# A change to a kernel

A Trainium2 kernel in Tile for eight cores. Each change is traced through the code before it is run; then its result is given, and at the end why.

## The inputs

From the reference program:

~~~python
kernel_name = 'mk_cond_resid_d2_seqx_r4_6ac598'
_drawn_inputs = setup_float32
def setup_float32(seed: int=0):
    np.random.seed(seed)
    _w = jnp.asarray
    def _rec_inputs():
        import jax
        import jax.numpy as jnp
        _rk = jax.random.key(0)
        x = 7.22e-05 + 1 * jax.random.normal(jax.random.fold_in(_rk, 1), (16, 256, 512), jnp.float32)
        _lenS = 256 - jax.random.randint(jax.random.fold_in(_rk, 7), (16,), 0, max(1, 256 // 4) + 1, jnp.int32)
        _lenS2 = 256 - jax.random.randint(jax.random.fold_in(_rk, 8), (16,), 0, max(1, 256 // 4) + 1, jnp.int32)
        cond_2048 = jax.random.bernoulli(jax.random.fold_in(_rk, 11), 0.5063, (16, 512)).astype(jnp.float32)
        return (x, cond_2048)
    x, cond_2048 = _rec_inputs()
    def _L0_cond_setup():
        import jax, jax.numpy as jnp
        import numpy as np
        NH = 8
        NEG = -1e+30
        key = jax.random.key(0)
        k1, k2, k3, k4 = jax.random.split(key, 4)
        B, D, T = (4, 256, 512)
        x = jax.random.normal(k1, (B, D, T), dtype=jnp.float32)
        mask = jax.random.randint(k2, (B, T), 0, 2).astype(jnp.float32)
        lim = float(np.sqrt(6.0 / (D + D)))
        Wq = jax.random.uniform(k3, (D, D), dtype=jnp.float32, minval=-lim, maxval=lim)
        Wo = jax.random.uniform(k4, (D, D), dtype=jnp.float32, minval=-lim, maxval=lim)
        return {'x': x, 'mask': mask, 'Wq': Wq, 'Wo': Wo}
    _L0_cond_all = _L0_cond_setup()
    _L0_cond_in = {k: v for k, v in _L0_cond_all.items() if k in ('Wq', 'Wo')}
    del _L0_cond_all
    def _L1_cond_setup():
        import jax, jax.numpy as jnp
        import numpy as np
        B, T, D = (16, 128, 512)
        key = jax.random.key(0)
        k0, k1, k2, k3 = jax.random.split(key, 4)
        scale = 1.0 / np.sqrt(D)
        return {'initial_state': jax.random.normal(k0, (B, D), jnp.float32), 'inputs': jax.random.normal(k1, (B, T, D), jnp.float32), 'W_ih': jax.random.normal(k2, (D, 3 * D), jnp.float32) * scale, 'W_hh': jax.random.normal(k3, (D, 3 * D), jnp.float32) * scale, 'b_ih': jnp.zeros((3 * D,), jnp.float32), 'b_hh': jnp.zeros((3 * D,), jnp.float32)}
    _L1_cond_all = _L1_cond_setup()
    _L1_cond_in = {k: v for k, v in _L1_cond_all.items() if k in ('W_ih', 'W_hh', 'b_ih', 'b_hh')}
    del _L1_cond_all
    return {'x': x, 'cond_2048': cond_2048, 'L0_cond_Wq': _L0_cond_in['Wq'], 'L0_cond_Wo': _L0_cond_in['Wo'], 'L1_cond_W_ih': _L1_cond_in['W_ih'], 'L1_cond_W_hh': _L1_cond_in['W_hh'], 'L1_cond_b_ih': _L1_cond_in['b_ih'], 'L1_cond_b_hh': _L1_cond_in['b_hh']}
def setup_float32(seed=0):
    import zlib
    import numpy as np
    out = dict(_drawn_inputs(seed))
    spreads = {'L1_cond_b_ih': (0.0, 0.1), 'L1_cond_b_hh': (0.0, 0.1)}
    factors = {}
    for name, (base, spread) in spreads.items():
        noise = np.random.default_rng([zlib.crc32(name.encode()), seed]).standard_normal(out[name].shape)
        drawn = base * np.exp(spread * noise) if base else spread * noise
        out[name] = jnp.asarray(drawn.astype(out[name].dtype))
    for name, factor in factors.items():
        out[name] = (out[name] * factor).astype(out[name].dtype)
    return out
def setup_inputs():
    return {k: jnp.asarray(v).astype(jnp.bfloat16) for k, v in setup_float32(0).items()}
~~~

## The kernel

This version passes the check below.

~~~python
import concourse.bass as bass
from concourse import mybir
BF = mybir.dt.bfloat16
F32 = mybir.dt.float32
I32 = mybir.dt.int32
AF = mybir.ActivationFunctionType
OP = mybir.AluOpType
AX = mybir.AxisListType
ET = mybir.EngineType
PSUM = bass.MemoryType.PSUM
L = 16
C = 16
N = 2 * C
J = 320
MID = J // 2
OFF = -500.0
SCALE = 32.0 ** -0.5
NEG = -1e30 / SCALE
SAFE = 1e26
TOL = 2.0 ** -5
GROUP = [list(range(8))]
GATES = {"r": 0, "z": 1, "n": 2}
ORDER = ("raa naa rba rab nab rbb nba nbb zaa zab ra rb zba zbb "
         "X Pra 1a 2a 1b 2b Pna ca ta Pza Prb Pnb ha cb "
         "tb 3a hb 4a 3b Pzb 4b")
PIECES = ((0, 4), (4, 4), (8, 2), (10, 2), (12, 2), (14, 2))
def input_shard_spec():
    ax = ("core_a", "core_b", "hbm")
    return {"x": (ax, None, None), "cond_2048": (ax, None)}
class K:
    pass
def kernel(tc, ins, outs):
    nc = tc.nc
    s = K()
    s.tc, s.nc, s.out = tc, nc, outs[0]
    x, cond = ins["x"], ins["cond_2048"]
    Wq, Wo = ins["L0_cond_Wq"], ins["L0_cond_Wo"]
    Wih, Whh = ins["L1_cond_W_ih"], ins["L1_cond_W_hh"]
    bih, bhh = ins["L1_cond_b_ih"], ins["L1_cond_b_hh"]
    with tc.tile_pool(name="const", bufs=1) as cp, tc.tile_pool(name="gw", bufs=3) as s.gw, \
            tc.tile_pool(name="pp", bufs=1, space=PSUM) as s.pp:
        s.cp = cp
        s.xn = cp.tile([128, 2, 2, 512], BF, name="xn")
        s.wqn = cp.tile([128, 2, 256], BF, name="wqn")
        s.won = cp.tile([128, 2, 256], BF, name="won")
        s.maskb = cp.tile([128, 2, 512], BF, name="maskb")
        s.condr = cp.tile([2, 512], BF, name="condr")
        s.wih = cp.tile([128, 4, 1536], BF, name="wih")
        s.whh = cp.tile([128, 4, 1536], BF, name="whh")
        s.brow = cp.tile([2, 1536], BF, name="brow")
        s.ident = cp.tile([128, 128], BF, name="ident")
        s.tri = cp.tile([128, 128], BF, name="tri")
        s.ones = cp.tile([128, 512], BF, name="ones")
        s.onesc = cp.tile([128, 1], F32, name="onesc")
        s.flag = cp.tile([1, 4], I32, name="flag")
        s.warm = cp.tile([1, 2], F32, name="warm")
        nc.sync.dma_start(out=s.wqn[:], in_=Wq[:, :].rearrange("(k p) d -> p k d", p=128))
        nc.scalar.dma_start(out=s.xn[:, 0], in_=x[0].rearrange("(k p) t -> p k t", p=128))
        nc.sync.dma_start(out=s.condr[:], in_=cond[:, :])
        nc.sync.dma_start(out=s.maskb[:], in_=cond[:, :].unsqueeze(0).broadcast_to([128, 2, 512]))
        nc.sync.dma_start(out=s.xn[:, 1], in_=x[1].rearrange("(k p) t -> p k t", p=128))
        nc.sync.dma_start(out=s.won[:], in_=Wo[:, :].rearrange("(k p) d -> p k d", p=128))
        nc.sync.dma_start(out=s.brow[0:1, :], in_=bih[:].unsqueeze(0))
        nc.sync.dma_start(out=s.brow[1:2, :], in_=bhh[:].unsqueeze(0))
        nc.sync.dma_start(out=s.wih[:], in_=Wih[:, :].rearrange("(k p) d -> p k d", p=128))
        nc.sync.dma_start(out=s.whh[:], in_=Whh[:, :].rearrange("(k p) d -> p k d", p=128))
        nc.vector.memset(s.ones[:], 1.0)
        nc.vector.memset(s.warm[:], 0.0)
        nc.scalar.activation(s.warm[:, 1:2], s.warm[:, 0:1], AF.Exp)
        nc.gpsimd.memset(s.ident[:], 0.0)
        nc.gpsimd.affine_select(out=s.ident[:], in_=s.ident[:], compare_op=OP.not_equal, fill=1.0, base=0,
                                pattern=[[-1, 128]], channel_multiplier=1)
        nc.gpsimd.affine_select(out=s.tri[:], in_=s.ones[:, 0:128], compare_op=OP.is_ge, fill=0.0, base=0,
                                pattern=[[1, 128]], channel_multiplier=-1)
        s.x1T = cp.tile([128, 4, L, 2, C], BF, name="x1T")
        s.xc = s.x1T[:].rearrange("p k l b c -> p k (l b c)")
        s.gi0 = [cp.tile([128, 4, 4, N], BF, name=f"gi0{a}") for a in range(3)]
        s.gi = cp.tile([128, L - 4, 12, N], BF, name="gi")
        s.wqT = cp.tile([128, 2, 256], BF, name="wqT")
        s.woT = cp.tile([128, 2, 256], BF, name="woT")
        s.V = cp.tile([128, 2, 4, 256], BF, name="V")
        s.bias = cp.tile([128, 12], F32, name="bias")
        s.bhn = cp.tile([128, 4, N], BF, name="bhn")
        s.mcol = cp.tile([128, 4, 2], BF, name="mcol")
        s.need = cp.tile([128, 1], F32, name="need")
        s.H = [cp.tile([128, 2, L, N], BF, name=f"H{i}") for i in range(2)]
        s.E = [[cp.tile([128, 2, 2, C + 1], BF, name=f"E{j}{i}") for i in range(2)] for j in range(3)]
        with tc.tile_pool(name="at", bufs=1) as s.ap, tc.tile_pool(name="aw", bufs=3) as s.aw, \
                tc.tile_pool(name="aps", bufs=6, space=PSUM) as s.sp:
            with tc.manual_schedule(engines={ET.PE, ET.DVE, ET.Activation}):
                attention(s)
        with tc.tile_pool(name="gt", bufs=1) as s.gp, tc.tile_pool(name="gps", bufs=1, space=PSUM) as s.gq:
            gru(s)
def total(s, v, dst):
    ps = s.gq.tile([1, 1], F32, name="psf", tag="pz0")
    s.nc.tensor.matmul(ps[:], v, s.onesc[:], start=True, stop=True)
    s.nc.vector.tensor_copy(dst, ps[:])
def load_flag(s, col):
    return s.nc.values_load(s.flag[0:1, col:col + 1], min_val=0, max_val=1024)
def project(s, ps, l0, l1, ms, bs=(0, 2)):
    o = ps.rearrange("p m (l b c) -> p m l b c", b=2, c=C)[:, :, :, bs[0]:bs[1], :]
    for j, m in enumerate(ms):
        for k in range(4):
            s.nc.tensor.matmul(o[:, j], s.wih[:, k, m * 128:(m + 1) * 128], s.x1T[:, k, l0:l1, bs[0]:bs[1], :],
                               start=k == 0, stop=k == 3)
def gates_of(s, l0, l1, m0, m1):
    a = m0 // 4
    return s.gi0[a][:, l0:l1, m0 - 4 * a:m1 - 4 * a, :] if l0 < 4 else s.gi[:, l0 - 4:l1 - 4, m0:m1, :]
def place(s, eng, ps, l0, l1, ms):
    n = len(ms)
    if eng == "act":
        for j, m in enumerate(ms):
            s.nc.scalar.activation(gates_of(s, l0, l1, m, m + 1)[:, :, 0, :], ps[:, j, :].rearrange("p (l n) -> p l n", n=N),
                                   AF.Identity, bias=s.bias[:, m:m + 1])
    else:
        s.nc.vector.tensor_tensor(gates_of(s, l0, l1, ms[0], ms[0] + n).rearrange("p l m n -> p m l n"),
                                  ps.rearrange("p m (l n) -> p m l n", n=N),
                                  s.bias[:, ms[0]:ms[0] + n].unsqueeze(2).unsqueeze(3).broadcast_to([128, n, l1 - l0, N]),
                                  op=OP.add)
def out_proj(s, ps, ctxT, b, h, part):
    nc = s.nc
    for i in range(2):
        t = slice((2 * h + i) * 128, (2 * h + i + 1) * 128)
        if part != 1:
            for dk in range(2):
                nc.tensor.matmul(ps[:, i, dk * 128:(dk + 1) * 128], s.xn[:, b, dk, t], s.ident[:],
                                 start=i == 0 and dk == 0, stop=False)
            nc.tensor.matmul(ps[:, i, :], ctxT[:, 0, t], s.woT[:, 0, :], start=False, stop=False)
        if part != 0:
            nc.tensor.matmul(ps[:, i, :], ctxT[:, 1, t], s.woT[:, 1, :], start=False, stop=i == 1)
def put_x1T(s, ps, b, h, engs):
    for i in range(2):
        f = s.nc.scalar.copy if engs[i] == "act" else s.nc.vector.tensor_copy
        f(s.x1T[:, 2 * h + i, :, b, :], ps[:, i, :].rearrange("p (c l) -> p l c", l=L))
def attention(s):
    tc, nc, ap, aw, pp, sp, V = s.tc, s.nc, s.ap, s.aw, s.pp, s.sp, s.V
    vec, act, pool, pe = nc.vector, nc.scalar, nc.gpsimd, nc.tensor
    big = lambda: sp.tile([128, 512], F32, name="s1")
    bank = lambda tag="mm": pp.tile([128, 512], F32, name="pu", tag=tag)
    copy = {"act": act.copy, "dve": vec.tensor_copy}
    jrow = ap.tile([128, 384], BF, name="jrow")
    jcol = ap.tile([128, 4], F32, name="jcol")
    mean = ap.tile([128, 1], BF, name="mean")
    Sel = ap.tile([128, 2, 4, 384], BF, name="Sel")
    SelT = [ap.tile([128, 3, 512], BF, name=f"SelT{b}") for b in range(2)]
    qc = [ap.tile([128, 2, 384], BF, name=f"qc{b}") for b in range(2)]
    Vc = [ap.tile([128, 2, 8, 33], BF, name=f"Vc{b}") for b in range(2)]
    V3 = [ap.tile([128, 4, 2, 33], BF, name=f"V3{b}") for b in range(2)]
    ctx = [ap.tile([128, 3, 256], BF, name=f"ctx{b}") for b in range(2)]
    vm = [ap.tile([128, 2], F32, name=f"vm{b}") for b in range(2)]
    off = [ap.tile([128, 512], BF, name=f"off{b}") for b in range(2)]
    ctxT = [ap.tile([128, 2, 512], BF, name=f"ctxT{b}") for b in range(2)]
    rcs = ap.tile([128, 2, 4, 3, 2, 1], F32, name="rcs")
    pool.iota(jrow[:, 0:J], pattern=[[1, J]], base=-MID, channel_multiplier=0, allow_small_or_imprecise_dtypes=True)
    pool.iota(jrow[:, J:384], pattern=[[1, 384 - J]], base=256 - MID, channel_multiplier=0, allow_small_or_imprecise_dtypes=True)
    pool.iota(jcol[:, 0:2], pattern=[[128, 2]], base=1, channel_multiplier=1, allow_small_or_imprecise_dtypes=True)
    for h in range(2):
        r = slice(64 * h, 64 * h + 64)
        pool.iota(jcol[r, 3:4], pattern=[[0, 1]], base=257, channel_multiplier=1, allow_small_or_imprecise_dtypes=True)
    pool.iota(jcol[:, 2:3], pattern=[[0, 1]], base=J - 127, channel_multiplier=1, allow_small_or_imprecise_dtypes=True)
    pool.memset(jcol[0:64, 2:3], -1000.0)
    pool.memset(mean[:], 1.0 / 512)
    pool.memset(s.onesc[:], 1.0)
    for b in range(2):
        pool.memset(V3[b][:], 0.0)
        pool.memset(ctx[b][0:64, 2, :], 0.0)
    wp = big()
    def warm(n, f=512):
        for _ in range(n):
            pe.matmul(wp[:, 0:f], s.ones[:, 0:128], s.ones[:, 0:f], start=True, stop=True)
    def select(b):
        for k in range(4):
            vec.tensor_scalar(Sel[:, b, k, :], jrow[:], rcol[:, k, b:b + 1], None, op0=OP.is_equal)
    def turn(src, dst, eng):
        pt = sp.tile([128, 2, 256], BF, name="pt", tag="s1")
        for dk in range(2):
            for ek in range(2):
                pe.transpose(pt[:, dk, ek * 128:(ek + 1) * 128], src[:, ek, dk * 128:(dk + 1) * 128], s.ident[:])
        copy[eng](dst[:], pt[:])
    def values(b, engs):
        for i in range(2):
            ps = big()
            for t in range(2):
                tb = 2 * i + t
                for dk in range(2):
                    pe.matmul(ps[:, 256 * t:256 * t + 256], s.xn[:, b, dk, tb * 128:(tb + 1) * 128], s.wqT[:, dk, :],
                              start=dk == 0, stop=dk == 1)
            copy[engs[i]](V[:, b, 2 * i:2 * i + 2, :], ps[:].rearrange("p (t e) -> p t e", t=2))
    def pack_q(b, e, eng):
        ps = big()
        for k in range(4):
            pe.matmul(ps[:, 0:384], V[:, b, k, 128 * e:128 * e + 128], Sel[:, b, k, :], start=k == 0, stop=k == 3)
        copy[eng](qc[b][:, e, :], ps[:, 0:384])
    def pack_v(b, eng):
        pt = sp.tile([128, 3, 256], BF, name="ptv", tag="s1")
        for jt in range(3):
            for e in range(2):
                pe.transpose(pt[:, jt, e * 128:(e + 1) * 128], qc[b][:, e, jt * 128:(jt + 1) * 128], s.ident[:])
        copy[eng](Vc[b][:, :, :, 0:32], pt[:, 0:2].rearrange("p t (h d) -> p t h d", h=8))
        v = pt[:, 2].rearrange("p (g q d) -> p g q d", q=2, d=32)
        for q in range(2):
            copy[eng](V3[b][64 * q:64 * q + 64, :, q, 0:32], v[64 * q:64 * q + 64, :, q, :])
    def mean_v(b):
        ps = big()
        for e in range(2):
            for k in range(4):
                pe.matmul(ps[:, e:e + 1], V[:, b, k, 128 * e:128 * e + 128], mean[:], start=k == 0, stop=k == 3)
        vec.tensor_copy(vm[b][:], ps[:, 0:2])
    def start():
        mc = s.mcol[:].rearrange("p (i k) b -> p i k b", i=2)
        for i in range(2):
            pool.memset(s.E[0][i][:], 0.0)
            for j in range(3):
                pool.tensor_copy(s.E[j][i][:, :, :, 0], mc[:, i])
    R = {}
    def ranks(b):
        r = R[b] = aw.tile([128, 512], F32, name="r")
        vec.tensor_tensor_scan(r[:], s.ones[:], s.maskb[:, b], 0.0, op0=OP.mult, op1=OP.add)
    def count(b):
        last = R[b][:, 511:512]
        for t in range(2):
            vec.tensor_tensor(Vc[b][:, t, :, 32:33], jcol[:, t:t + 1].unsqueeze(2).broadcast_to([128, 8, 1]),
                              last.unsqueeze(2).broadcast_to([128, 8, 1]), op=OP.is_le)
        for q in range(2):
            h = slice(64 * q, 64 * q + 64)
            vec.tensor_tensor(V3[b][h, :, q, 32:33], jcol[h, 3:4].unsqueeze(2).broadcast_to([64, 4, 1]),
                              last[h].unsqueeze(2).broadcast_to([64, 4, 1]), op=OP.is_le)
    def spread(b):
        pool.tensor_scalar(off[b][:], s.maskb[:, b], -1.0, 1.0, op0=OP.mult, op1=OP.add)
        r2 = aw.tile([128, 512], F32, name="r2")
        pool.tensor_tensor(r2[:], R[b][:], s.maskb[:, b], op=OP.mult)
        for jt in range(3):
            pool.tensor_scalar(SelT[b][:, jt, :], r2[:], jcol[:, jt:jt + 1], None, op0=OP.is_equal)
    P = {}
    def score(*us):
        todo = []
        for b, e, u in us:
            p = P[b, e, u] = aw.tile([128, 2, J], BF, name="P", bufs=10)
            for i in range(2):
                ps = big()
                todo.append((p[:, i, :], ps))
                if u == 0:
                    for q in range(2):
                        j = 32 * (2 * i + q)
                        pe.matmul(ps[64 * q:64 * q + 64, 0:J], qc[b][j:j + 32, e, 256:J], qc[b][j:j + 32, e, 0:J],
                                  start=True, stop=True, tile_position=(j, 64 * q))
                else:
                    j, kt = 64 * ((u - 1) // 2) + 32 * i, (u - 1) % 2
                    pe.matmul(ps[:, 0:J], qc[b][j:j + 32, e, kt * 128:(kt + 1) * 128], qc[b][j:j + 32, e, 0:J],
                              start=True, stop=True, tile_position=(j, 0))
        for p, ps in todo:
            act.activation(p, ps[:, 0:J], AF.Exp, scale=SCALE)
    starts = (0, 128, J - 128)
    def weigh(b, e, i):
        pc = pp.tile([128, 3, 2, 33], F32, name="pc", tag="mm" if i else "pc")
        g = 2 * e + i
        for t, o in enumerate(starts):
            pe.matmul(pc[:, t], P[b, e, 0][:, i, o:o + 128], V3[b][:, g], start=True, stop=False)
            for kt in range(2):
                for q in range(2):
                    pe.matmul(pc[:, t, q, :], P[b, e, 1 + 2 * i + kt][:, q, o:o + 128], Vc[b][:, kt, 2 * g + q, :],
                              start=False, stop=kt == 1 and q == 1)
        rc = rcs[:, b, g]
        vec.reciprocal(rc, pc[:, :, :, 32:33])
        o = ctx[b][:, :, 64 * g:64 * g + 64].rearrange("p t (q d) -> p t q d", q=2)
        for p, t in ((slice(0, 128), slice(0, 2)), (slice(64, 128), slice(2, 3))):
            n, m = p.stop - p.start, t.stop - t.start
            vec.tensor_tensor(o[p, t], pc[p, t, :, 0:32], rc[p, t].broadcast_to([n, m, 2, 32]), op=OP.mult)
    def unpack(b, e):
        o = big()
        for jt in range(3):
            pe.matmul(o[:], ctx[b][:, jt, e * 128:(e + 1) * 128], SelT[b][:, jt, :], start=jt == 0, stop=jt == 2)
        for c in (slice(0, 256), slice(256, 512)) if e else (slice(0, 512),):
            vec.scalar_tensor_tensor(ctxT[b][:, e, c], off[b][:, c], vm[b][:, e:e + 1], o[:, c], op0=OP.mult, op1=OP.add)
    def project_out(b, h, engs):
        o = big()[:].rearrange("p (i d) -> p i d", i=2)
        out_proj(s, o, ctxT[b], b, h, 2)
        put_x1T(s, o, b, h, engs)
    def small():
        ps = big()[:, 0:24].rearrange("p (m o) -> p m o", o=2)
        for m in range(12):
            pe.matmul(ps[:, m, :], s.brow[:, m * 128:(m + 1) * 128], s.ones[0:2, 0:2] if m < 8 else s.ident[0:2, 0:2],
                      start=True, stop=True)
        vec.tensor_copy(s.bias[:], ps[:, :, 0])
        vec.tensor_copy(s.bhn[:], ps[:, 8:12, 1:2].broadcast_to([128, 4, N]))
    warm(6)
    turn(s.wqn, s.wqT, "act")
    ps = pp.tile([128, 2, 4, 2], F32, name="psm", tag="pc")
    for k in range(4):
        pe.matmul(ps[:, 0, k, :], s.condr[:, k * 128:(k + 1) * 128], s.ident[0:2, 0:2], start=True, stop=True)
    vec.tensor_copy(s.mcol[:], ps[:, 0])
    rcol = ap.tile([128, 4, 2], F32, name="rcol")
    wcol = ap.tile([128, 4, 2], F32, name="wcol")
    vec.tensor_scalar(wcol[:], s.mcol[:], -2 * OFF, OFF, op0=OP.mult, op1=OP.add)
    warm(1, 256)
    for k in range(4):
        pe.matmul(ps[:, 1, k, :], s.tri[:], s.mcol[:, k, :], start=True, stop=k == 0)
        for i in range(k):
            pe.matmul(ps[:, 1, k, :], s.ones[:, 0:128], s.mcol[:, i, :], start=False, stop=i == k - 1)
    vec.scalar_tensor_tensor(rcol[:], ps[:, 1], -1.0 - MID, wcol[:], op0=OP.add, op1=OP.min)
    cmax = ap.tile([128, 4], F32, name="cmax")
    select(0)
    values(0, ("act", "dve"))
    values(1, ("act", "act"))
    select(1)
    pack_q(0, 0, "act")
    pack_q(0, 1, "act")
    ranks(0)
    score((0, 0, 0), (0, 0, 1))
    pack_v(0, "dve")
    count(0)
    spread(0)
    mean_v(0)
    pack_q(1, 0, "dve")
    score((0, 0, 2), (0, 0, 3))
    pack_q(1, 1, "dve")
    ranks(1)
    weigh(0, 0, 0)
    score((0, 0, 4), (0, 1, 0))
    pack_v(1, "dve")
    mean_v(1)
    count(1)
    spread(1)
    start()
    score((0, 1, 1), (0, 1, 2))
    weigh(0, 0, 1)
    turn(s.won, s.woT, "dve")
    score((0, 1, 3), (0, 1, 4))
    weigh(0, 1, 0)
    unpack(0, 0)
    score((1, 0, 0), (1, 0, 1))
    small()
    weigh(0, 1, 1)
    score((1, 0, 2), (1, 0, 3))
    unpack(0, 1)
    weigh(1, 0, 0)
    score((1, 0, 4), (1, 1, 0))
    project_out(0, 0, ("dve", "dve"))
    score((1, 1, 1), (1, 1, 2))
    weigh(1, 0, 1)
    project_out(0, 1, ("dve", "dve"))
    score((1, 1, 3), (1, 1, 4))
    act.activation(s.warm[:, 1:2], P[1, 1, 4][0:1, 1, 0:1], AF.Sigmoid)
    weigh(1, 1, 0)
    unpack(1, 0)
    gates = [(f().rearrange("p (m n) -> p m n", m=4), range(a, a + 4))
             for f, a in ((lambda: big()[:], 0), (lambda: big()[:], 4), (lambda: bank("pc")[:], 8))]
    for p, ms in gates[0:1]:
        project(s, p, 0, 4, ms, (0, 1))
    weigh(1, 1, 1)
    vec.tensor_reduce(cmax[:, 0:1], rcol[:], axis=AX.XY, op=OP.max)
    for p, ms in gates[1:3]:
        project(s, p, 0, 4, ms, (0, 1))
    unpack(1, 1)
    Z = [f()[:].rearrange("p (i d) -> p i d", i=2) for f in (bank, big)]
    for h in range(2):
        out_proj(s, Z[h], ctxT[1], 1, h, 0)
    for h in range(2):
        out_proj(s, Z[h], ctxT[1], 1, h, 1)
        put_x1T(s, Z[h], 1, h, ("act", "act") if h else ("dve", "dve"))
    for (p, ms), eng in zip(gates, ("dve", "dve", "act")):
        project(s, p, 0, 4, ms, (1, 2))
        place(s, eng, p, 0, 4, ms)
    m1 = ap.tile([128, 8], F32, name="m1")
    r1 = ap.tile([128, 48], F32, name="r1")
    mc = s.mcol[:].rearrange("p k b -> p (k b)")
    rv = rcs[:].rearrange("p b g t q o -> p (b g t q o)")
    vec.scalar_tensor_tensor(m1[:], mc, 1.0, mc, op0=OP.subtract, op1=OP.mult)
    vec.tensor_reduce(cmax[:, 1:2], m1[:], axis=AX.X, op=OP.max, apply_absolute_value=True)
    vec.tensor_scalar(cmax[:, 0:1], cmax[:, 0:1], J - 0.5 - MID, None, op0=OP.is_gt)
    vec.tensor_scalar(cmax[:, 1:2], cmax[:, 1:2], 0.0, None, op0=OP.is_gt)
    vec.tensor_scalar(r1[:], rv, 2.0, None, op0=OP.is_le)
    vec.scalar_tensor_tensor(r1[:], rv, 1.0 / SAFE, r1[:], op0=OP.is_ge, op1=OP.mult)
    vec.tensor_reduce(cmax[:, 2:3], r1[:], axis=AX.X, op=OP.min)
    vec.tensor_scalar(cmax[:, 2:3], cmax[:, 2:3], 0.5, None, op0=OP.is_lt)
    vec.reduce_max(s.need[:], cmax[:, 0:3], axis=AX.X)
def attention_max(s):
    tc, nc, pp = s.tc, s.nc, s.gq
    with tc.tile_pool(name="mt", bufs=1) as mp, tc.tile_pool(name="mw", bufs=2) as mw:
        wqp = mp.tile([128, 2, 4, 2, 64], BF, name="wqp")
        qa = mp.tile([128, 2, 4, 512], BF, name="qa")
        ka = mp.tile([128, 2, 4, 512], BF, name="ka")
        xm = mp.tile([128, 2, 2, 512], BF, name="xm")
        nrow = mp.tile([1, 2, 512], BF, name="nrow")
        orow = mp.tile([1, 4, 512], BF, name="orow")
        ctx = mp.tile([128, 2, 4, 256], BF, name="ctxm")
        ctxT = mp.tile([128, 2, 2, 512], BF, name="ctxTm")
        V = mp.tile([128, 8, 8, 33], BF, name="Vm")
        nc.vector.memset(V[:, :, :, 32:33], 1.0)
        nc.vector.tensor_copy(V[:, :, :, 0:32], s.V[:].rearrange("p b t (h d) -> p (b t) h d", d=32))
        nc.vector.memset(orow[:], 1.0)
        nc.vector.memset(wqp[:], 0.0)
        for dk in range(2):
            nc.vector.tensor_copy(wqp[:, dk, :, :, 0:32], s.wqT[:, dk, :].rearrange("p (g s d) -> p g s d", g=4, s=2))
        nc.vector.tensor_scalar(nrow[:], s.maskb[0:1], NEG * -1.0, NEG, op0=OP.mult, op1=OP.add)
        for b in range(2):
            nc.vector.tensor_tensor(xm[:, b], s.xn[:, b], s.maskb[:, b:b + 1, :].broadcast_to([128, 2, 512]), op=OP.mult)
            for g in range(4):
                ps = pp.tile([128, 512], F32, name="ps1", tag="pr0")
                for dk in range(2):
                    nc.tensor.matmul(ps[:], wqp[:, dk, g].rearrange("p s d -> p (s d)"), xm[:, b, dk, :],
                                     start=dk == 0, stop=dk == 1)
                for q in range(2):
                    r = slice(64 * q, 64 * q + 32)
                    nc.vector.tensor_copy(ka[r, b, g, :], ps[r, :])
                    nc.vector.tensor_copy(qa[r, b, g, :], ka[r, b, g, :])
            for base in (32, 96):
                nc.sync.dma_start(out=ka[base:base + 1, b], in_=nrow[:, b:b + 1, :].broadcast_to([1, 4, 512]))
                nc.sync.dma_start(out=qa[base:base + 1, b], in_=s.maskb[0:1, b:b + 1, :].broadcast_to([1, 4, 512]))
                nc.sync.dma_start(out=ka[base + 1:base + 2, b], in_=orow[:])
        for b in range(2):
            for g in range(4):
                mx = mw.tile([128, 2, 4], F32, name="mx")
                for q in range(2):
                    r = slice(64 * q, 64 * q + 33)
                    for qt in range(4):
                        s1 = pp.tile([128, 512], F32, name="s1", tag=f"pr{qt % 2}")
                        nc.tensor.matmul(s1[:], qa[r, b, g, qt * 128:(qt + 1) * 128], ka[r, b, g, :], start=True, stop=True)
                        nc.vector.reduce_max(mx[:, q, qt:qt + 1], s1[:], axis=AX.X)
                nm = mw.tile([128, 8], BF, name="nm")
                nc.vector.tensor_scalar(nm[:], mx[:].rearrange("p s q -> p (s q)"), -1.0, None, op0=OP.mult)
                pt = pp.tile([8, 128], BF, name="ptm", tag="pn0")
                nc.tensor.transpose(pt[:], nm[:], s.ident[:])
                nmT = mw.tile([8, 128], BF, name="nmT")
                nc.vector.tensor_copy(nmT[:], pt[:])
                P = mw.tile([128, 4, 2, 512], BF, name="Pm", bufs=1)
                for q in range(2):
                    r = slice(64 * q, 64 * q + 34)
                    nc.sync.dma_start(out=qa[64 * q + 33:64 * q + 34, b, g].rearrange("o (q k) -> o q k", q=4),
                                      in_=nmT[4 * q:4 * q + 4, :])
                    for kt in range(4):
                        s2 = pp.tile([128, 512], F32, name="s2m", tag=f"pz{kt % 2}")
                        nc.tensor.matmul(s2[:], ka[r, b, g, kt * 128:(kt + 1) * 128], qa[r, b, g, :], start=True, stop=True)
                        nc.scalar.activation(P[:, kt, q], s2[:], AF.Exp, scale=SCALE)
                pc = pp.tile([128, 4, 2, 33], F32, name="pcm", tag="pn1")
                for q in range(2):
                    for qt in range(4):
                        for kt in range(4):
                            nc.tensor.matmul(pc[:, qt, q, :], P[:, kt, q, qt * 128:(qt + 1) * 128], V[:, 4 * b + kt, 2 * g + q, :],
                                             start=kt == 0, stop=kt == 3)
                rc = mw.tile([128, 4, 2, 1], F32, name="rcm")
                nc.vector.reciprocal(rc[:], pc[:, :, :, 32:33])
                nc.vector.tensor_tensor(ctx[:, b, :, 64 * g:64 * g + 64].rearrange("p t (q d) -> p t q d", q=2),
                                        pc[:, :, :, 0:32], rc[:].broadcast_to([128, 4, 2, 32]), op=OP.mult)
        for b in range(2):
            for ek in range(2):
                pt = pp.tile([128, 512], BF, name="ptc", tag=f"pz{ek}")
                for tb in range(4):
                    nc.tensor.transpose(pt[:, tb * 128:(tb + 1) * 128], ctx[:, b, tb, ek * 128:(ek + 1) * 128], s.ident[:])
                nc.vector.tensor_copy(ctxT[:, b, ek, :], pt[:])
            for h in range(2):
                ps = pp.tile([128, 2, 256], F32, name="pom", tag=f"pr{h}")
                out_proj(s, ps[:], ctxT[:, b], b, h, 2)
                put_x1T(s, ps[:], b, h, ("act", "dve"))
        for g in range(4):
            for a in range(3):
                ps = pp.tile([128, 4, 4 * N], F32, name="pgm", tag=f"pz{a % 2}")
                ms = range(4 * a, 4 * a + 4)
                project(s, ps[:], 4 * g, 4 * g + 4, ms)
                place(s, "dve", ps[:], 4 * g, 4 * g + 4, ms)
def gru(s):
    tc, nc, gp, gw, pp, gq, xc = s.tc, s.nc, s.gp, s.gw, s.pp, s.gq, s.xc
    H, E = s.H, s.E
    O = [gp.tile([32 * n, 512 if l + n < L else 520], BF, name=f"O{l}") for l, n in PIECES]
    every = [gp.tile([32 * n, 8, 512 if l + n < L else 520], BF, name=f"every{l}") for l, n in PIECES]
    nc.gpsimd.memset(O[-1][:], 0.0)
    def preload(t, a, i):
        p = gq.tile([128, 2, N], F32, name=f"p{'rzn'[a]}{i}")
        m = a * 4 + 2 * i
        src = gates_of(s, t, t + 1, m, m + 2)[:, 0] if a < 2 else s.bhn[:, 2 * i:2 * i + 2, :]
        nc.tensor.matmul(p[:], s.ident[:], src, start=True, stop=False)
        return p
    def run(seq):
        v = lambda a: a[:].rearrange("p k (b c) -> p k b c", b=2)
        with tc.manual_schedule(engines={ET.PE, ET.DVE, ET.Activation}):
            ahead = {(a, i): preload(seq[0][0], a, i) for i in range(2) for a in (0, 2, 1)}
            for j, (t, hin, hout, after) in enumerate(seq):
                ps, cnt, w = dict(ahead), {}, {}
                for tok in ORDER.split():
                    if tok == "X":
                        rest = after(t) if after else []
                    else:
                        step(t, j, seq, ps, ahead, cnt, w, tok, hin, hout, v)
                for f in rest:
                    f()
    def step(t, j, seq, ps, ahead, cnt, w, tok, hin, hout, v):
        if tok[0] == "P":
            a, i = GATES[tok[1]], "ab".index(tok[2])
            if j + 1 < len(seq):
                ahead[a, i] = preload(seq[j + 1][0], a, i)
            return
        if len(tok) == 3:
            a, i, h = GATES[tok[0]], "ab".index(tok[1]), "ab".index(tok[2])
            for m in range(2):
                for k in (2 * h, 2 * h + 1):
                    c = cnt[a, i] = cnt.get((a, i), 0) + 1
                    o = (a * 4 + 2 * i + m) * 128
                    nc.tensor.matmul(ps[a, i][:, m, :], s.whh[:, k, o:o + 128], hin[h][:, k % 2], start=False, stop=c == 8)
            return
        op, i = tok[0], "ab".index(tok[1])
        if op != "4":
            w[tok] = gw.tile([128, 2, N], F32 if op == "r" else BF, name=f"w{op}{i}")
        g = lambda o: w[f"{o}{tok[1]}"]
        if op == "r":
            nc.scalar.activation(w[tok][:], ps[0, i][:], AF.Sigmoid)
        elif op == "c":
            nc.scalar.activation(w[tok][:], ps[1, i][:], AF.Sigmoid, scale=-1.0)
        elif op == "1":
            nc.vector.tensor_tensor(w[tok][:], ps[2, i][:], g("r")[:], op=OP.mult)
        elif op == "2":
            nc.vector.tensor_tensor(w[tok][:], g("1")[:], gates_of(s, t, t + 1, 8 + 2 * i, 10 + 2 * i)[:, 0], op=OP.add)
        elif op == "t":
            nc.scalar.activation(w[tok][:], g("2")[:], AF.Tanh)
        elif op == "h":
            nc.vector.scalar_tensor_tensor(v(w[tok]), v(g("c")), 1.0, hin[i], op0=OP.subtract, op1=OP.mult)
        elif op == "3":
            nc.vector.tensor_tensor(w[tok][:], g("c")[:], g("t")[:], op=OP.mult)
        else:
            nc.vector.tensor_tensor(hout[i], v(g("3")), v(g("h")), op=OP.subtract)
    def at(t):
        return [H[i][:, :, t, :].rearrange("p k (b c) -> p k b c", b=2) for i in range(2)]
    def sweep(Ein, Eout, after=None):
        return [(t, [e[:, :, :, 0:C] for e in Ein] if t == 0 else at(t - 1),
                 [e[:, :, :, 1:C + 1] for e in Eout] if t == L - 1 and Eout else at(t), after) for t in range(L)]
    def jump(ends, starts, dm, or_):
        d = gw.tile([128, 2, 2, 2, C - 1], F32, name="d")
        for i in range(2):
            nc.vector.tensor_tensor(d[:, i], ends[i][:, :, :, 0:C - 1], starts[i][:, :, :, 1:C], op=OP.subtract)
        mx = gw.tile([128, 1], F32, name="mx")
        nc.vector.tensor_reduce(mx[:], d[:].rearrange("p i a b c -> p (i a b c)"), axis=AX.X, op=OP.max, apply_absolute_value=True)
        nc.vector.scalar_tensor_tensor(dm, mx[:], TOL, or_[:], op0=OP.is_gt, op1=OP.max)
    od = s.out[:, :, :].rearrange("r c t -> (r c) t").rearrange("(r n l) t -> l n r t", r=8, l=L)
    def send(dst, src):
        with tc.collective(replica_groups=GROUP, shared_outs=[dst[:]], sems=1) as cc:
            (recv,) = cc.sems
            cc.remote_dma_broadcast_einops(dst[:], src[:], remote_sem=recv, repeat="R p f -> S p R f")
            cc.wait_inc(recv, 16, acquire=[dst[:]])
    def piece(i):
        l, n = PIECES[i]
        cut = i == len(PIECES) - 1
        parts = []
        for h in range(2 if cut else 1):
            ks = range(2 * h, 2 * h + 2) if cut else range(4)
            po = pp.tile([32 * n, len(ks), 128], F32, name="po", tag="pc" if h else "mm")
            for j, k in enumerate(ks):
                nc.tensor.matmul(po[:, j, :], xc[:, k, l * N:(l + n) * N], s.ident[:], start=True, stop=False)
                nc.tensor.matmul(po[:, j, :], H[k // 2][:, k % 2, l:l + n, :].rearrange("p l n -> p (l n)"), s.ident[:],
                                 start=False, stop=True)
            parts.append((O[i][0:32 * n, ks[0] * 128:(ks[-1] + 1) * 128], po[:].rearrange("p k d -> p (k d)")))
        def rest():
            for o, p in parts:
                nc.scalar.copy(o, p)
            send(every[i], O[i])
        return rest
    def store(i):
        l, n = PIECES[i]
        for q in range(n):
            nc.sync.dma_start(out=od[l + q], in_=every[i][32 * q:32 * q + 32, :, 0:512])
    def first(t):
        if t >= 12:
            return []
        m = 3 * (t % 4)
        g = 4 * (t // 4 + 1)
        ps = pp.tile([128, 3, 4 * N], F32, name="psg", tag="pc" if t % 2 else "mm")
        project(s, ps[:], g, g + 4, range(m, m + 3))
        return [lambda: place(s, "dve", ps[:], g, g + 4, range(m, m + 3))]
    def second(t):
        for i, (l, n) in enumerate(PIECES):
            if t == l + n:
                return [piece(i)] + ([lambda: store(i - 1)] if i else [])
        return []
    run(sweep(E[0], E[1], first) + sweep(E[1], None, second))
    doubt = gw.tile([128, 1], F32, name="doubt")
    jump(at(L - 1), E[1], doubt[:], s.need)
    total(s, doubt[:], O[-1][0:1, 512:513])
    piece(len(PIECES) - 1)()
    for i in range(len(PIECES) - 2, len(PIECES)):
        store(i)
    bad = gw.tile([1, 1], F32, name="bad")
    nc.vector.reduce_sum(bad[:], every[-1][0:1, :, 512], axis=AX.X)
    nc.vector.tensor_copy(s.flag[:, 1:2], bad[:])
    again = load_flag(s, 1)
    with tc.If(again > 0):
        for i in range(2):
            nc.vector.tensor_copy(E[2][i][:, :, :, 1:C + 1], at(L - 1)[i])
        total(s, s.need[:], s.flag[:, 0:1])
        need = load_flag(s, 0)
        with tc.If(need > 0):
            attention_max(s)
            for i in range(2):
                nc.vector.memset(E[2][i][:, :, :, 1:C + 1], 0.0)
        run(sweep(E[2], E[1]))
        bad2 = gw.tile([128, 1], F32, name="bad2")
        none = gw.tile([128, 1], F32, name="none")
        nc.vector.memset(none[:], 0.0)
        jump([e[:, :, :, 1:C + 1] for e in E[1]], E[2], bad2[:], none)
        total(s, bad2[:], s.flag[:, 2:3])
        more = load_flag(s, 2)
        with tc.If(more > 0):
            with tc.For_i(0, C // 2, 1):
                run(sweep(E[1], E[2]) + sweep(E[2], E[1]))
        for i in range(2):
            nc.vector.tensor_copy(at(L - 1)[i], E[1][i][:, :, :, 1:C + 1])
        for i in range(len(PIECES)):
            piece(i)()
            store(i)
~~~

## The check

Each version is built for the chip and then run in the instruction-level simulator with its race detector on. The run must end, and the outputs must be finite and agree with the reference within bounds. A version can fail by a data race, a semaphore race, a deadlock, NaN or inf, wrong values, a read of memory that it has not written, or a refusal by the build. The simulator fills memory that was never written with NaN and refuses most reads of bytes that still belong to an earlier tile. Tile gives a tile its slot at its first write; tiles of one tag take their slots in the order in which the code first writes them, while other ready work may be reordered; a deadlock over slots is found when the kernel is built.

## Change 1, to the kernel above

~~~diff
--- before.py
+++ after.py
@@ -535,17 +535,25 @@
             (recv,) = cc.sems
             cc.remote_dma_broadcast_einops(dst[:], src[:], remote_sem=recv, repeat="R p f -> S p R f")
             cc.wait_inc(recv, 16, acquire=[dst[:]])
+    PO = {}
+    def piece_x(i):
+        l, n = PIECES[i]
+        cut = 2 if i == len(PIECES) - 1 else 1
+        for h in range(cut):
+            ks = range(4 * h // cut, 4 * (h + 1) // cut)
+            po = PO[i, h] = pp.tile([32 * n, len(ks), 128], F32, name="po", tag="pc" if h else "mm")
+            for j, k in enumerate(ks):
+                nc.tensor.matmul(po[:, j, :], xc[:, k, l * N:(l + n) * N], s.ident[:], start=j == 0, stop=False)
     def piece(i):
         l, n = PIECES[i]
-        cut = i == len(PIECES) - 1
+        cut = 2 if i == len(PIECES) - 1 else 1
         parts = []
-        for h in range(2 if cut else 1):
-            ks = range(2 * h, 2 * h + 2) if cut else range(4)
-            po = pp.tile([32 * n, len(ks), 128], F32, name="po", tag="pc" if h else "mm")
+        for h in range(cut):
+            ks = range(4 * h // cut, 4 * (h + 1) // cut)
+            po = PO[i, h]
             for j, k in enumerate(ks):
-                nc.tensor.matmul(po[:, j, :], xc[:, k, l * N:(l + n) * N], s.ident[:], start=True, stop=False)
                 nc.tensor.matmul(po[:, j, :], H[k // 2][:, k % 2, l:l + n, :].rearrange("p l n -> p (l n)"), s.ident[:],
-                                 start=False, stop=True)
+                                 start=False, stop=j == len(ks) - 1)
             parts.append((O[i][0:32 * n, ks[0] * 128:(ks[-1] + 1) * 128], po[:].rearrange("p k d -> p (k d)")))
         def rest():
             for o, p in parts:
@@ -565,13 +573,17 @@
         project(s, ps[:], g, g + 4, range(m, m + 3))
         return [lambda: place(s, "dve", ps[:], g, g + 4, range(m, m + 3))]
     def second(t):
+        rest = []
         for i, (l, n) in enumerate(PIECES):
+            if t == l + n - 1:
+                piece_x(i)
             if t == l + n:
-                return [piece(i)] + ([lambda: store(i - 1)] if i else [])
-        return []
+                rest = [piece(i)] + ([lambda: store(i - 1)] if i else [])
+        if t == L - 1:
+            rest.append(lambda: jump(at(L - 1), E[1], doubt[:], s.need))
+        return rest
+    doubt = gw.tile([128, 1], F32, name="doubt")
     run(sweep(E[0], E[1], first) + sweep(E[1], None, second))
-    doubt = gw.tile([128, 1], F32, name="doubt")
-    jump(at(L - 1), E[1], doubt[:], s.need)
     total(s, doubt[:], O[-1][0:1, 512:513])
     piece(len(PIECES) - 1)()
     for i in range(len(PIECES) - 2, len(PIECES)):
@@ -602,5 +614,6 @@
         for i in range(2):
             nc.vector.tensor_copy(at(L - 1)[i], E[1][i][:, :, :, 1:C + 1])
         for i in range(len(PIECES)):
+            piece_x(i)
             piece(i)()
             store(i)
~~~

### Trace

1. Hunks in order.
 - Hunk 1 adds `PO` and `piece_x(i)`. It takes the PSUM tile `po` (tag "mm", or "pc" for the second half of the last piece) and issues the `xc` matmuls with `start=j == 0`. `piece(i)` now fetches `PO[i, h]` and adds only the `H` matmuls, with `stop=j == len(ks) - 1`.
 - Hunk 2 rewrites `second(t)`. It calls `piece_x(i)` one step before the piece, assigns `rest` where it used to return, and appends `jump` at t = 15. `doubt` is created before `run`.
 - Hunk 3 adds `piece_x(i)` to the redo loop inside `tc.If(again > 0)`.

2. Ranges. `cut` becomes 1 or 2. For cut 1, h = 0, `range(0, 4)`. For cut 2, h = 0 gives `range(0, 2)` and h = 1 gives `range(2, 4)`. These equal the old ranges. The output columns in `parts` use `ks[0]` and `ks[-1]`, so they are unchanged.

3. Do the new accumulation flags still sum x1 and H? A four-k tile is 4 × 128 × 4 = 2048 bytes, one bank.
 - The matmul at j = 0 has `start=True`. By the Trainium skill's PSUM page, that clears the written bits of the whole bank over the quadrants written: 128 partitions for n = 4, 64 for n = 2.
 - The `xc` matmuls at j = 1, 2, 3 have start False, find clear bits on their own columns, and overwrite.
 - Every `H` matmul then finds its bits set and adds.
 - All outputs of one tile cover the same partitions, so no quadrant is left uncleared. The result is x1 + H, and `start=j == 0` closes this.

4. Can another group clear those bits in the step between `piece_x` and `piece`? Pool `pp` has one buffer per tag.
 - The gate tiles `pr`, `pz` and `pn` come from `gq`, in other banks, and two live tiles do not share a bank.
 - `psg` in `first` shares "mm" and "pc", but only for t < 12 of the first sweep, and `place` empties each tile at the end of its step.
 - No interference arises here.

5. Slots under tag "mm" in the second sweep.
 - `piece_x` runs at t = 3, 7, 9, 11, 13, 15, and `piece` at t = 4, 8, 10, 12, 14 and once after the run.
 - Each piece's `nc.scalar.copy` is issued at the end of its step. Piece 0's copy at the end of step 4 precedes the new `po` at step 7. Piece 4's copy at the end of step 14 precedes `piece_x(5)` in step 15.
 - TensorE waits there for a ScalarE copy whose own inputs are matmuls already ahead in the TensorE queue. No cycle forms.
 - `piece_x(5)` also takes "pc", last held by `psg` of t = 11 in the first sweep, which `place` has drained.
 - `total` uses "pz0". Deadlock is not found.

6. The moved `jump`. At t = 15, `second` appends it, and `run` executes `for f in rest: f()` after every token of step 15.
 - Tokens 4a and 4b have by then been issued, writing `hout`, which is `at(15)` since `Eout` is None.
 - The reads of `E[1]` columns 1 to 15 concern values from the first sweep's last step.
 - `s.need` is written by `attention`.
 - `doubt` is bound before `run` calls the closure. Its tag is its own, and its first write is in `jump`, ahead of the read in `total`. Its operands are SBUF tiles on VectorE, the same instructions as before.
 - This move holds.

7. The redo branch calls `piece_x(i)` then `piece(i)()` in turn, so each `PO[i, h]` is overwritten by a fresh tile before its use. `attention_max` and its rewrite of `x1T` come earlier in the code. Nothing is wrong here.

8. Now the control flow of `second`. The old line was `return [piece(i)] + ([lambda: store(i - 1)] if i else [])`; the new one assigns `rest = ...` and lets the loop go on. Which `i` does the lambda read when it is called?
 - `i` is a local of `second`, captured as a variable. The lambda looks it up at call time.
 - Formerly the return froze `i` at the matching piece. Now `for i, (l, n) in enumerate(PIECES)` runs to its end, leaving `i` = 5.
 - The lambda is called only by `for f in rest`, after `second` has returned.
 - So each such lambda performs `store(5 - 1)`, which is `store(4)`. `piece(i)` is called eagerly inside the loop, so its index is right.

9. By hand.
 - t = 4: i = 0 matches, and `if i` is false, so there is no store. `piece(0)`'s rest copies `O[0]` and sends it into `every[0]`.
 - t = 8: i = 1 matches. `rest` holds piece 1's closure and the lambda. The loop continues through i = 2 to 5 with no further match (l+n-1 is 9, 11, 13, 15). At call time the lambda issues `store(4)`, not `store(0)`.
 - `store(4)` has l = 12, n = 2 and issues `nc.sync.dma_start(out=od[l + q], in_=every[i][32 * q:32 * q + 32, :, 0:512])` for q = 0, 1, from `every[4]`.

10. Who writes `every[4]` before that? Its only writer is `send(every[4], O[4])` in piece 4's `rest`, which is issued at the end of step t = 14. In the first pass, neither `gru` nor the setup puts anything else into `every[4]`; the one memset is on `O[-1]`. At t = 8 the tile has had no write and so has no slot by Tile's rule. The DMA precedes the only writer in code order, so dependency tracking makes the later write follow the read and never the reverse. The same premature read comes at t = 10 and t = 12.

11. At t = 14, `rest` runs piece 4's send first and then `store(4)`, which is right there by coincidence. After the run the explicit loop issues `store(4)` and `store(5)`.

12. Consequence for the output: `store(0)` to `store(3)` never run outside the redo branch, so time offsets l = 0 to 11 of `od` are left unstored. That would be a second failure, of unwritten or wrong output. It shows only after the read at t = 8.

13. Weighing. The accumulation split, the slots, and the moved `jump` stand. The late-bound `i` is certain on every schedule: the store at step 8 of the second sweep reads the gather tile of piece 4 before anything has written it. Whether the build objects to a tile without a slot or the simulator objects to the bytes, the fault is a read of unwritten memory. It is met before the missing output rows can be compared. The forecast is failure by that read.

Verdict before the run: it reads memory that it has not written, or goes out of bounds (chance of passing: 3 in 100).

### Result

The version read memory that it had not written, or went out of bounds.

~~~text
concourse.bass_interp.WorkerFailure: Worker process crashed during simulation: 1 (exit code 1), 2 (exit code 1), 3 (exit code 1), 4 (exit code 1), 5 (exit code 1), 6 (exit code 1), 7 (exit code 1), 8 (exit code 1)
Worker 1 raised RuntimeError: Attempt to read data for sbuf tensor every12_888 (id: 100) accessed memory that's potentially conflicting with
- P_505 (line 238, id: 78)
- P_512 (line 238, id: 79)
- P_560 (line 238, 
~~~

## Trying a fix

Steps 8 to 10 found it: `every12_888` is the gather tile of piece 4 (l = 12), read by `store(4)` from the late-bound lambda at t = 8. The listed `P_505` and `P_512` are likely earlier tiles on its bytes; the message is cut. The lambda must keep its own `i`.

~~~diff
--- before.py
+++ after.py
@@ -579,5 +579,5 @@
                 piece_x(i)
             if t == l + n:
-                rest = [piece(i)] + ([lambda: store(i - 1)] if i else [])
+                rest = [piece(i)] + ([lambda i=i: store(i - 1)] if i else [])
         if t == L - 1:
             rest.append(lambda: jump(at(L - 1), E[1], doubt[:], s.need))
~~~

The default argument freezes `i` at the match, so t = 8, 10, 12 and 14 issue `store(0)` to `store(3)`, each after its own send, and the last two stores stay explicit. The missing rows return with the same line. What the first fault hid is the split accumulation group, the held PSUM slots and the moved `jump`; the bank-wide clear at j = 0 and the order of copies speak for all three. Chance of passing: 93 in 100.

The patched version passed the check.

The pass confirms that the default argument on `i` cures the fault: each store again reads its own piece's gather tile. The patched version was not run on a chip. It gives up nothing of the change, neither the early `piece_x` nor the moved `jump`, and adds no order. No run tested either of those two parts alone. The bank-wide clear and the order of the copies speak only for the accumulation group and the held slots; the moved `jump` rests on step 6. The other lambda in `second`, which calls `jump`, captures no loop variable and needs no mending.

## Why change 1 failed

The rule is in the code and in Python: a lambda looks up a captured variable when it is called. Before the change, the `return` at the matching piece ended the loop and so froze `i` for `store(i - 1)`; that protected these lines.

A chip would be harmed too. By the code, outside the redo branch rows l = 0 to 11 of `od` are never stored (not run).

The trace in hindsight. The forecast was right, and by the real cause. Step 8 decided it; steps 9 and 10 followed it to `every[4]`.

Step 11 is false in "which is right there by coincidence": the lambda of t = 14 was made with `i` = 4 and should run `store(3)`. What holds is only that `every[4]`, the source of `store(4)`, has its writer ahead of that read.

Step 10's "has no slot" is not contradicted by the message: it shows that the tile has an address in the built program, but at bytes that the simulator still counted to `P` tiles when they were read.

Step 13 left open whether the build or the simulator would object. The result settles it: the simulator did.

Step 12's missing stores are a real second effect of the same line, and the patched version lacks it. That version keeps the split accumulation and the moved `jump`, so steps 3 to 7 agree with its pass.

To carry over. When a `return` inside a loop becomes an assignment and the loop runs on, check each lambda made there: if it is called after the loop has ended, a loop variable it captures has the loop's last value.
